# A change to a kernel

A Trainium2 kernel in raw Bass. Each change is traced through the code before it is run; then its result is given, and at the end why.

## The inputs

From the reference program:

~~~python
kernel_name = 'mk_xattn_ffn_d4_seqx_r4_f731e7'
~~~

The reference program's inputs, by name, type and shape:

~~~text
x: float32 [2, 1024, 256]
ctx_1024: float32 [2, 64, 256]
itok_BxS_8_8191: int32 [2, 1024]
itok_BxS2_1_8191: int32 [2, 64]
mask_BxSxS2_if1: int32 [2, 1024, 64]
L0_xattn_w_cq: float32 [256]
L0_xattn_b_cq: float32 []
L0_xattn_w_c: float32 [256]
L0_xattn_b_c: float32 []
L0_xattn_w_q: float32 [256]
L0_xattn_b_q: float32 []
L0_xattn_W_l: float32 [256, 1024]
L0_xattn_b_l: float32 [256]
L0_ffn_wqkv: float32 [2, 256, 1536]
L0_ffn_q_scale: float32 [2, 64]
L0_ffn_k_scale: float32 [2, 64]
L0_ffn_wo: float32 [2, 512, 256]
L0_ffn_ln_g: float32 [2, 256]
L0_ffn_ln_b: float32 [2, 256]
L0_ffn_w1: float32 [2, 256, 1364]
L0_ffn_b1: float32 [2, 1364]
L0_ffn_w2: float32 [2, 682, 256]
L0_ffn_b2: float32 [2, 256]
L1_ffn_w_router: float32 [8, 256]
L1_ffn_w_gate: float32 [512, 256]
L1_ffn_w_down: float32 [8, 256, 512]
L2_xattn_w_q: float32 [256, 256]
L2_xattn_b_q: float32 [256]
L2_xattn_w_k: float32 [256, 256]
L2_xattn_b_k: float32 [256]
L2_xattn_w_v: float32 [256, 256]
L2_xattn_b_v: float32 [256]
L2_xattn_w_o: float32 [256, 256]
L2_xattn_b_o: float32 [256]
L2_ffn_clip_x: float32 [1]
L2_ffn_clip_down: float32 [1]
L2_ffn_w_gate: float32 [704, 256]
L2_ffn_w_up: float32 [704, 256]
L2_ffn_w_down: float32 [256, 704]
L3_xattn_W_q: float32 [256, 256]
L3_xattn_W_k: float32 [256, 256]
L3_xattn_W_v: float32 [256, 256]
L3_xattn_W_o: float32 [256, 256]
L3_ffn_gate_w: float32 [256, 8]
L3_ffn_w1: float32 [8, 256, 512]
L3_ffn_w2: float32 [8, 512, 256]
~~~

## The kernel

This version passes the check below. Parts that the changes do not touch are left out, as marked.

~~~python
from contextlib import ExitStack
import numpy as np
import concourse.bass as bass
from concourse import mybir
ALU = mybir.AluOpType
ACT = mybir.ActivationFunctionType
AX = mybir.AxisListType
F32 = mybir.dt.float32
BF16 = mybir.dt.bfloat16
I32 = mybir.dt.int32
U32 = mybir.dt.uint32
P = 128
# ... lines 13 to 20 left out
class Signal:
    def __init__(self, sem):
        self.sem, self.base, self.per = sem, LIFT, 0
# ... lines 24 to 26 left out
    def at(self, turn, k=1):
        return turn * self.per + (self.base + k)
    def before(self, turn, k=1):
        return turn * self.per + (self.base + k - self.per)
    def close(self, turns=1):
        self.base += self.per * turns
class Chain:
    def __init__(self, sem):
        self.sem = sem
# ... lines 36 to 52 left out
class Signals:
    def __init__(self, new):
        self.ln_var = new("ln_var")
        self.ln_rstd = new("ln_rstd")
# ... lines 57 to 131 left out
        self.cT_kept = new("cT_kept")
# ... lines 133 to 206 left out
def stats_pool(e, p, it, b):
    s, k = e.s, it + b * TILES
    p.wait_ge(s.ln_var.sem, s.ln_var.at(it, b + 1))
    p.tensor_tensor(e.rstd[:, bass.ds(k, 1)], flat(e.mean_var[:, bass.ds(k, 1), 1:2]), e.neg_half[:, 0:1], ALU.pow)\
     .then_inc(s.ln_rstd.sem, 1)
# ... lines 212 to 223 left out
def group_stats_pool(e, p, g):
    s, own = e.s, slice(g * GROUP, (g + 1) * GROUP)
    p.wait_ge(s.ln_var.sem, s.ln_var.at(0, g + 1))
    p.tensor_tensor(e.rstd[:, own], e.mean_var[:, own, 1], e.neg_half[:, 0:GROUP], ALU.pow).then_inc(s.ln_rstd.sem, 1)
# ... lines 228 to 312 left out
    def __init__(self, e, ctx):
        sb = memory(e, ctx, "l0_xattn_in")
        self.w_l = sb("w_l", [P, 8, D])
        self.wcol = sb("wcol", [P, DCH, 3])
        self.b3 = sb("b3", [P, 3])
        self.b_l = sb("b_l", [P, D])
        super().__init__(e, "l0_xattn", ((self.w_l, "L0_W_l"), (self.wcol, "L0_w3"), (self.b3, "L0_b3")))
        self.rows = ((self.b_l, "L0_b_l"),)
        self.all += 16 * len(self.rows)
def prologue(e, following):
# ... lines 323 to 329 stand in the diff
                own = slice(g * GROUP, (g + 1) * GROUP)
# ... lines 331 to 337 stand in the diff
            load_ahead(e, sp, following)
            for to, of in following.rows:
                sp.dma_start(to[:], e.dram[of].broadcast_to((P, D))).then_inc(following.loaded, 16)
        @block.gpsimd
        def _(p):
            chain = e.chain["pool"]
            chain.begin(p)
            chain.link(p.memset(e.neg_half[:], -0.5))
            p.memset(e.ones[:], 1.0)
            for g in range(GROUPS):
# ... lines 348 to 359 left out
    end(1, s.ln_var, s.ln_rstd)
def l0_xattn(e, given, ffn):
    nc, s, d, ps = e.nc, e.s, e.dram, e.ps
    with ExitStack() as ctx:
# ... lines 364 to 375 left out
        uv = sb("uv", [P, 2, 2, D])
        uvT = sb("uvT", [P, 2, 4, P])
        top = sb("top", [P, BATCH])
        gtop = sb("gtop", [BATCH, 1])
        gtop_row = sb("gtop_row", [BATCH, P])
        ngtop = sb("ngtop", [P, BATCH])
        b_att = sb("b_att", [P, ALL_TILES])
        b_att_sum = sb("b_att_sum", [P, BATCH])
        rden = sb("rden", [P, BATCH])
        q2c = sb("q2c", [P, BATCH, DCH])
# ... lines 386 to 392 stand in the diff
            s.prep_psum.each(1)
            @block.tensor
            def _(pe):
                pe.wait_ge(given.loaded, given.all)
                for ch in range(DCH):
                    mm = pe.matmul(ps[0][0:1, 0:BATCH * CTX], wcol[:, ch, 2:3], e.ctxT[:, ch, :, :],
                                   start=ch == 0, stop=ch == DCH - 1)
                mm.then_inc(s.prep_psum.sem, 1)
            @block.vector
            def _(v):
# ... lines 403 to 406 left out
                dve.begin(v)
                dve.link(v.memset(q_bias[:], 0.0))
                dve.link(v.tensor_reduce(b_sum[:], b3[0:1, :], AX.X, ALU.add))
                v.wait_ge(s.prep_psum.sem, s.prep_psum.at(0))
                v.tensor_scalar(q_bias[0:1, :], ps[0][0:1, 0:BATCH * CTX], b_sum[0:1, 0:1], None, ALU.add)
        s.prep_psum.close()
        both = (s.c_kept, s.cT_kept, s.c_ready, s.cT_psum, s.cT_ready, s.scores_psum, s.max_ready, s.probsT_psum, s.probsT_ready,
                s.mix_ready, s.out_psum, s.x_done, s.bias_added)
        each = (s.probs_ready, s.mix_psum, s.mixT_psum, s.mixT_ready)
        begin(1, *both)
# ... lines 417 to 423 stand in the diff
                sp.dma_start(ffn.rot[:], d["rotary"]).then_inc(ffn.rot_loaded, 16)
                load_up(sp, ffn.w1, d["L0_w1"][0:1], ffn.w1_loaded)
            @block.tensor
            def _(pe):
                def transposes(it):
                    pe.wait_ge(s.c_ready.sem, s.c_ready.at(it))
                    pe.wait_ge(s.cT_ready.sem, s.cT_ready.before(it))
                    for b in range(BATCH):
                        for ch in range(DCH):
                            mm = pe.transpose(ps[C_BANK][:, (b * DCH + ch) * P:(b * DCH + ch + 1) * P], e.cs[:, b, ch * P:(ch + 1) * P], e.ident[:])
# ... lines 434 to 493 left out
            def _(act_):
                def copy_c(it):
                    act_.wait_ge(s.cT_psum.sem, s.cT_psum.at(it))
                    act_.wait_ge(s.scores_psum.sem, s.scores_psum.before(it))
                    act_.wait_ge(s.cT_kept.sem, s.cT_kept.before(it))
# ... lines 499 to 532 left out
            def _(v):
# ... lines 534 to 551 left out
                    v.wait_ge(s.mixT_psum.sem, s.mixT_psum.before(it, 2))
                    for b in range(BATCH):
                        v.wait_ge(s.mix_psum.sem, s.mix_psum.at(it, b + 1))
                        u = v.tensor_scalar(uv[:, b, 0, :], ps[MIX + b][:, 0:D], a_rec[:, b:b + 1], None, ALU.mult)
                    dve.link(u)
                    v.wait_ge(s.c_kept.sem, s.c_kept.at(it))
                    v.tensor_tensor(uv[:, :, 1, :], uv[:, :, 0, :], pair_of(c_all[:], it), ALU.mult).then_inc(s.mix_ready.sem, 1)
                def add(it):
                    v.wait_ge(s.out_psum.sem, s.out_psum.at(it))
                    v.wait_ge(s.bias_added.sem, s.bias_added.at(it))
# ... lines 562 to 567 stand in the diff
                    normal(three)
                    maxima(two)
                    mixed(one)
                def step(one, two, three, four):
                    if three is not None:
                        maxima(three)
                    if four is not None:
                        normal(four)
                    if two is not None:
                        mixed(two)
# ... lines 578 to 580 left out
            def _(p):
                with p.Fori(0, TILES) as it:
                    p.wait_ge(s.c_ready.sem, s.c_ready.at(it))
                    p.tensor_copy(pair_of(c_all[:], it), e.cs[:]).then_inc(s.c_kept.sem, 1)
                    p.tensor_tensor(pair_of(e.x[:], it), pair_of(e.x[:], it), b_l[:].unsqueeze(1).broadcast_to((P, BATCH, D)), ALU.add)\
                     .then_inc(s.bias_added.sem, 1)
                    p.wait_ge(s.cT_ready.sem, s.cT_ready.at(it))
                    p.tensor_copy(pair_of(cT_all[:], it), e.cT[:].rearrange("p b c n -> p b (c n)")).then_inc(s.cT_kept.sem, 1)
        end(TILES, *both, *each)
        s.max_ready.each(2)
        for n in (s.allreduce, s.maxima_turned, s.maximum_spread, s.probs_ready, s.mix_ready):
            n.each(1)
# ... lines 593 to 599 stand in the diff
                v.tensor_reduce(top[:], nmax[:].rearrange("p (b t) -> p b t", b=BATCH), AX.X, ALU.min, negate=True)\
                 .then_inc(s.max_ready.sem, 1)
                turned_maximum_dve(e, v, gtop[:], gtop_row[:], BATCH, 2)
                v.tensor_scalar(ngtop[:], ps[2][:, P:P + BATCH], -1.0, None, ALU.mult).then_inc(s.max_ready.sem, 1)
                v.wait_ge(s.sums_psum.sem, s.sums_psum.at(0, 1))
                v.tensor_copy(weighted[:], ps[1][:, 0:D]).then_inc(s.mix_ready.sem, 1)
                dve.link(v.reciprocal(rden[:], ps[0][:, 0:BATCH]))
                v.wait_ge(s.sums_psum.sem, s.sums_psum.at(0, 2))
                for b in range(BATCH):
                    dve.link(v.tensor_scalar(q2c[:, b, :], ps[3 + b][:, 0:DCH], rden[:, b:b + 1], 1.0 / SPREAD, ALU.mult, ALU.mult))
                for b in range(BATCH):
                    for ch in range(DCH):
                        v.scalar_tensor_tensor(w_c[:, b, ch, :], w_l[:, 6 + ch, :], q2c[:, b, ch:ch + 1],
                                               w_l[:, ch, :], ALU.mult, ALU.add)
            @block.scalar
            def _(act_):
                act_.wait_ge(s.max_ready.sem, s.max_ready.at(0, 2))
                for b in range(BATCH):
                    ex = nc.scalar.activation(b_att[:, b * TILES:(b + 1) * TILES], nmax[:, b * TILES:(b + 1) * TILES], ACT.Exp,
                                              bias=ngtop[:, b:b + 1], scale=-1.0, accum_out=b_att_sum[:, b:b + 1])
# ... lines 620 to 625 stand in the diff
                each = ALL_TILES // PARTS_OF_SUM
                for n in range(each):
                    for part in range(PARTS_OF_SUM):
                        k = part * each + n
                        mm = pe.matmul(ps[1][part * SPREAD:(part + 1) * SPREAD, 0:D], b_att[:, k:k + 1].broadcast_to((P, SPREAD)),
                                       c_all[:, k, :], start=n == 0, stop=n == each - 1, skip_group_check=True)
                mm.then_inc(s.sums_psum.sem, 1)
                pe.wait_ge(s.mix_ready.sem, s.mix_ready.at(0))
                for ch in range(DCH):
                    for b in range(BATCH):
                        own = slice(b * P // BATCH, (b + 1) * P // BATCH)
                        mm = pe.matmul(ps[3 + b][:, ch:ch + 1], weighted[own, ch * P:(ch + 1) * P], e.ones[own, 0:1],
                                       start=ch == 0, stop=True, skip_group_check=True)
                mm.then_inc(s.sums_psum.sem, 1)
        for n in (s.allreduce, s.maxima_turned, s.maximum_spread, s.probs_ready, s.sums_psum, s.max_ready, s.mix_ready):
            n.close()
# ... lines 642 to 648 stand in the diff
                    pe.wait_ge(s.ln_var.sem, s.ln_var.at(it - OUT_BANKS))
                    for b in range(BATCH):
                        for ch in range(DCH):
                            mm = pe.matmul(ps[2 + it % OUT_BANKS][:, b * D:(b + 1) * D], cT_all[:, it + b * TILES, ch * P:(ch + 1) * P],
                                           w_c[:, b, ch, :], start=ch == 0, stop=ch == DCH - 1, skip_group_check=True)
                    mm.then_inc(s.out_psum.sem, 1)
            @block.vector
            def _(v):
                dve.begin(v)
                for it in range(TILES):
# ... lines 659 to 670 left out
            def _(p):
# ... lines 672 to 681 left out
                for it in range(TILES):
                    p.wait_ge(s.ln_var.sem, s.ln_var.at(it))
                    p.tensor_tensor(e.rstd[:, it::TILES], e.mean_var[:, it::TILES, 1], e.neg_half[:, 0:BATCH], ALU.pow).then_inc(s.ln_rstd.sem, 1)
        end(TILES, *each)
HEADS, DH = 8, 64
# ... lines 687 to 709 left out
def l0_ffn(e, ffn):
    nc, s, d, ps = e.nc, e.s, e.dram, e.psum
    dve, act, pool = (e.chain[n] for n in ("dve", "act", "pool"))
    with ExitStack() as ctx:
# ... lines 714 to 744 left out
        h2 = sb("h2", [P, BATCH, D])
        h2T = sb("h2T", [P, DCH, BATCH, P])
        gate = sb("gate", [P, FCH, P])
        ff = sb("ff", [P, FCH, P])
        w1_loaded, rot_loaded = ffn.w1_loaded, ffn.rot_loaded
        turns = LAYERS * HALF
        four = (s.ys_ready, s.yT_psum, s.hT_ready, s.qk_psum, s.v_psum, s.sq_ready, s.v_ready, s.ss_ready, s.norm_ready, s.q_norm_ready,
                s.rot_ready, s.qkT_psum, s.qT_ready, s.kT_ready, s.rden_ready, s.rden_wide, s.mixed_psum, s.mix_ready, s.mixT_psum,
                s.mixT_ready, s.out_psum, s.y1_ready, s.shift_psum, s.shift_var, s.shift_rstd, s.h2_ready, s.h2T_psum,
                s.h2T_ready, s.y1b_ready, s.ffn_out, s.y_done)
# ... lines 755 to 760 stand in the diff
            def __init__(self, layer, i, q, opens=False, closes=False):
                self.opens, self.closes, self.q = opens and q < BATCH, closes, q
                self.layer, self.i, self.turn = layer, i, layer * HALF + i
                self.odd, self.b, self.k = q // 2, q % 2, q + 1
                self.t = i * 2 + self.odd
        Q, K = 0, 1
        Q_T, K_T = 0, 1
        SCORES, RDEN_T, MIXED, OUT, SHIFTED, H2_T = 2, 2, 3, 4, 4, 5
        V, HIDDEN, DOWN, Y_T = 6, (6, 7, 6), 7, 3
        def layers(engine, order, columns, first, step):
# ... lines 771 to 786 left out
                    one, two, three = (Item(layer, i, q, True) for q in range(3))
                    first(one)
                    step(None, None, one, two)
                    step(None, one, two, three)
            with engine.Fori(0, LAYERS - 1) as layer:
                turns_of(layer, False)
                with engine.Fori(HALF - 1, HALF) as i:
                    with engine.Fori(0, 1) as start:
                        turn(layer, i, (layer + 1, start), True)
            with engine.Fori(LAYERS - 1, LAYERS) as layer:
# ... lines 797 to 803 stand in the diff
                    first = layer * HALF
                    sp.wait_ge(s.rot_ready.sem, s.rot_ready.at(first, 0))
                    sp.dma_start(rot[:], d["rotary"]).then_inc(rot_loaded, 16)
                    sp.wait_ge(s.hid_psum.sem, s.hid_psum.at(first, 0))
                    load_up(sp, w1, d["L0_w1"][bass.ds(layer, 1)], w1_loaded)
            @block.gpsimd
            def _(p):
                def rstd_of(i, q):
                    m = Item(LAYERS - 1, i, q)
                    k = m.t + m.b * TILES
                    p.wait_ge(s.ln_var.sem, s.ln_var.at(i, m.k))
                    p.tensor_tensor(e.rstd[:, bass.ds(k, 1)], flat(e.mean_var[:, bass.ds(k, 1), 1:2]), e.neg_half[:, 0:1], ALU.pow)\
                     .then_inc(s.ln_rstd.sem, 1)
# ... lines 817 to 999 left out
            def _(a):
# ... lines 1001 to 1055 left out
                def gates(m, pair):
                    a.wait_ge(s.hid_psum.sem, s.hid_psum.at(m.turn, FPAIRS * (m.k - 1) + pair + 1))
                    a.wait_ge(s.ff_ready.sem, s.ff_ready.at(m.turn, FPAIRS * (m.k - 2) + pair + 1))
                    for j in (2 * pair, 2 * pair + 1):
                        col, of = 2 * DCH + FCH + j, (2 * (j % 2) + 1) * P
                        if j < FCH - 1:
                            g = nc.scalar.activation(gate[:, j, :], ps[:, HIDDEN[pair], of:of + P], ACT.Gelu, bias=cols[:, col:col + 1])
                        else:
                            g = nc.scalar.activation(gate[0:LAST, j, :], ps[GATE_UNITS, HIDDEN[pair], 2 * P:3 * P], ACT.Gelu,
                                                     bias=cols[GATE_UNITS, col:col + 1])
                    g.then_inc(s.gate_ready.sem, 1)
# ... lines 1067 to 1072 stand in the diff
                        if now.opens and now.q == 0:
                            norm_columns(now)
                        probs(now)
                    if new:
                        squares(new)
                    if now:
                        copy_pT(now)
                    if new:
                        copy_v(new)
                    if now:
# ... lines 1083 to 1097 left out
            def _(v):
# ... lines 1099 to 1217 left out
                    v.wait_ge(s.ffn_out.sem, s.ffn_out.at(m.turn, m.k))
                    v.wait_ge(s.y1b_ready.sem, s.y1b_ready.at(m.turn, m.k))
                    to = e.x if m.closes else y
                    v.tensor_tensor(tile_of(to, m.t, m.b), ps[:, DOWN, 0:D], y1b[:, m.b, :], ALU.add).then_inc(s.y_done.sem, 1)
                def stats_of(i, q):
                    m = Item(LAYERS - 1, i, q)
                    k = m.t + m.b * TILES
                    v.wait_ge(s.y_done.sem, s.y_done.at(m.turn, m.k))
                    dve.link(v.memset(e.bn[:, m.b, :], 0.0))
                    dve.link(v.bn_stats(e.bn[:, m.b, :], tile_of(e.x, m.t, m.b)))
# ... lines 1228 to 1233 stand in the diff
                        v.tensor_copy(mask_even[:, i, :], mask32[:, min(i, 1), :])
                def step(old, now, new, after):
                    if now:
                        maxima(now)
                        copy_pT(now, 0)
                        reciprocals(now)
                        copy_pT(now, 1)
                    if new and new.opens and new.q == 0 and new.closes:
                        tables(new.layer)
                    if new:
# ... lines 1244 to 1275 left out
        end(HALF, s.ln_var, s.ln_rstd)
# ... lines 1277 to 1283 left out
def l1_xattn(e, *following):
    nc, s, ps = e.nc, e.s, e.ps
    dve = e.chain["dve"]
    with ExitStack() as ctx:
        sb = memory(e, ctx, "l1_xattn")
        first_mask = sb("first_mask", [P, CTX])
        mask = sb("causal", [P, TILES, CTX], BF16)
        a = sb("a", [P, BATCH, CTX])
        den = sb("a_den", [P, BATCH])
        rec = sb("a_rec", [P, BATCH])
        nmax = sb("nmax", [P, BATCH])
        aT = sb("aT", [P, P])
# ... lines 1296 to 1302 stand in the diff
                load_ahead(e, sp, *following)
            @block.tensor
            def _(pe):
                pe.wait_ge(s.mask_ready.sem, s.mask_ready.at(0))
                def transposes(it):
                    for b in range(BATCH):
                        transpose_c(e, pe, it, b, b)
                def scores(it):
                    for b in range(BATCH):
                        pe.wait_ge(s.cT_ready.sem, s.cT_ready.at(it, b + 1))
# ... lines 1313 to 1369 left out
            def _(v):
# ... lines 1371 to 1382 left out
                         .then_inc(s.max_ready.sem, 1)
                def reciprocals(it):
                    for b in range(BATCH):
                        v.wait_ge(s.probs_ready.sem, s.probs_ready.at(it, b + 1))
                        v.reciprocal(rec[:, b:b + 1], den[:, b:b + 1]).then_inc(s.mix_ready.sem, 1)
                def add(it):
                    for b in range(BATCH):
                        v.wait_ge(s.mix_ready.sem, s.mix_ready.at(it, b + 1))
                        v.wait_ge(s.mix_psum.sem, s.mix_psum.at(it, b + 1))
                        dve.link(v.scalar_tensor_tensor(tile_of(e.x, it, b), ps[6 + b][:, 0:D], rec[:, b:b + 1],
# ... lines 1393 to 1398 stand in the diff
                def step(now, new, after):
                    reciprocals(now)
                    if new is not None:
                        maxima(new)
                    if after is not None:
                        normal(after)
                    add(now)
                turns_of_tiles(v, dve, first, step)
            @block.gpsimd
            def _(p):
# ... lines 1409 to 1455 left out
def route(e, ctx, stage, given, plan, n_tiles, w_gate=None, spare=None):
# ... lines 1457 to 1498 left out
    if not dropping:
        filled = sb("filled", [P, E8, ALL_TILES])
        ends = sb("ends", [P, 2, E8])
        base = sb("base", [P, E8])
        past = sb("past", [P, n_tiles, E8])
        expert_f = sb("expert_f", [P, n_tiles])
    LOGITS, SUMS, PLACES, HIDDEN = 2, 3, 4, 5
    HBANKS = 3
    table_rows = plan.table.rearrange("(t p) d -> p t d", p=P)
    begin(ALL_TILES, s.c_ready, s.hidden_psum, s.hidden_ready)
# ... lines 1509 to 1515 stand in the diff
                sp.wait_ge(s.ones_set.sem, s.ones_set.at(0))
                for g in range(GROUPS):
                    sp.dma_start(plan.in_pairs[:, g * ITEMS // GROUPS:(g + 1) * ITEMS // GROUPS, :],
                                 rows[:, ALL_TILES:ALL_TILES + ITEMS // (2 * GROUPS), :].rearrange("p t (a d) -> p (t a) d", d=D))\
                      .then_inc(plan.cleared, 16)
                for g in range(PAIRS):
                    sp.wait_ge(s.hidden_ready.sem, s.hidden_ready.at(0, 2 * g + 2))
                    sp.dma_start(table_rows[:, 2 * g:2 * g + 2, :], rows[:, 2 * g:2 * g + 2, :]).then_inc(plan.table_kept, 16)
            else:
                for g in range(PAIRS):
# ... lines 1526 to 1590 left out
        def _(v):
            dve.begin(v)
            v.wait_ge(s.ln_rstd.sem, s.ln_rstd.base)
# ... lines 1594 to 1651 left out
            else:
                dve.link(v.tensor_tensor(filled[:], count.unsqueeze(2).broadcast_to((P, E8, ALL_TILES)),
                                         const[:, of_p][:, 0:ALL_TILES].unsqueeze(1).broadcast_to((P, E8, ALL_TILES)), ALU.is_gt))
                dve.link(v.tensor_reduce(base[:], filled[:], AX.X, ALU.add))
                dve.link(v.tensor_copy(ends[:, 0, :], base[:]))
# ... lines 1657 to 1661 left out
                dve.link(v.tensor_tensor(base[:], ends[:, at, :], base[:], ALU.subtract))
                dve.link(v.tensor_scalar(base[:], base[:], float(P), None, ALU.mult))
                dve.link(v.tensor_tensor(rank[:], rank[:], base[:].unsqueeze(1).broadcast_to((P, ALL_TILES, E8)), ALU.add))
# ... lines 1665 to 1821 left out
            cp = v.tensor_copy(ffn.d_row[:], ps[self.BANK + 1][:, 0:D])
        cp.then_inc(s.up_w_ready.sem, 1)
def shared_hidden_experts(e, ctx, stage, plan, w_down, quantiser):
    nc, s, ps = e.nc, e.s, e.ps
    n_tiles, rows, pairs = DROPPING_TILES, plan.rows, plan.pairs
    hT = memory(e, ctx, stage)("hT", [P, 2, MCH, P])
    gathered = [e.dma_sem(f"{stage}_gathered{t}") for t in range(n_tiles)]
    scattered = e.dma_sem(f"{stage}_scattered")
    OUT = 3
    SCALED_FROM, CLIPPED_FROM, TURNED_FROM = 1, 4, 11
# ... lines 1832 to 1838 stand in the diff
            def gather(t):
                p.indirect_dma_start(rows[:, t, :], None, plan.table, bass.IndirectOffsetOnAxis(ap=plan.token[:, t:t + 1], axis=0))\
                 .then_inc(gathered[t], 16)
            p.wait_ge(plan.table_kept, 16 * PAIRS)
            p.wait_ge(plan.cleared, 16 * GROUPS)
            for t in range(HIDDEN_AHEAD):
                gather(t)
            for t in range(n_tiles):
                if t + HIDDEN_AHEAD < n_tiles:
                    gather(t + HIDDEN_AHEAD)
# ... lines 1849 to 1900 left out
def own_experts(e, ctx, stage, plan, n_tiles, up_weight, down_weight):
# ... lines 1902 to 1905 left out
    c_all, rows, pairs, expert_of, token, to_pair = plan.c_all, plan.rows, plan.pairs, plan.expert_of, plan.token, plan.to_pair
    row = sb("row", [P, WIDTH, D])
    rowT = sb("rowT", [P, WIDTH, DCH, P])
    upT = sb("upT", [P, WIDTH, MCH, P])
    y = sb("y", [P, WIDTH, D])
    per = DCH * MOE_HID // D
    up_w = c_all[:, 0:WIDTH * per, :].rearrange("p (j a) d -> p j (a d)", j=WIDTH)
    gathered = [e.dma_sem(f"{stage}_gathered{j}") for j in range(WIDTH)]
    scattered = [e.dma_sem(f"{stage}_scattered{j}") for j in range(WIDTH)]
    three = (s.row_copied, s.rowT_psum, s.rowT_ready, s.up_psum, s.upT_ready, s.down_psum, s.y_copied, s.up_w_ready, s.y_free)
# ... lines 1916 to 1922 stand in the diff
                p.indirect_dma_start(rows[:, t, :], None, plan.table, bass.IndirectOffsetOnAxis(ap=token[:, t:t + 1], axis=0))\
                 .then_inc(gathered[t % WIDTH], 16)
            def gather_behind(t):
                turn, j = divmod(t, WIDTH)
                if t + WIDTH < n_tiles:
                    p.wait_ge(s.row_copied.sem, s.row_copied.at(turn, j + 1))
                    gather(t + WIDTH)
            def landed(t):
                p.wait_ge(scattered[t % WIDTH], 16 * (t // WIDTH + 1))
                p.sem_inc(s.y_free.sem, 1)
# ... lines 1933 to 2025 left out
                    copy_weights(after)
            v.wait_ge(plan.table_kept, 16 * PAIRS)
            pipeline(v, dve, turns, WIDTH, Slots, first, step)
    end(turns, *three)
def experts_return(e, stage, plan, back, with_stats):
    nc, s = e.nc, e.s
    dve, pool = e.chain["dve"], e.chain["pool"]
    returned = [e.dma_sem(f"{stage}_returned{t}") for t in range(TILES)]
    begin(1, s.x_done)
    if with_stats:
# ... lines 2036 to 2042 stand in the diff
                sp.dma_start(back.rearrange("p (b t c) d -> p b t (c d)", b=BATCH, c=CHOICES)[:, :, t, :],
                             plan.in_pairs.rearrange("p (b t c) d -> p b t (c d)", b=BATCH, c=CHOICES)[:, :, t, :]).then_inc(returned[t], 16)
            if not with_stats:
                for t in range(TILES):
                    sp.wait_ge(s.x_done.sem, s.x_done.at(t))
                    sp.dma_start(by_batch(e.out)[:, :, t, :], by_batch(e.x[:])[:, :, t, :]).then_inc(e.stored, 16)
                sp.wait_ge(e.stored, TILES * 16)
        @block.gpsimd
        def _(p):
            def first_choice(t):
# ... lines 2053 to 2055 left out
            def rstd(g):
# ... lines 2057 to 2060 left out
                p.tensor_tensor(by_batch(e.rstd[:].unsqueeze(2))[:, :, two, 0], var, e.neg_half[:, 0:2 * BATCH].rearrange("p (b t) -> p b t", b=BATCH),
                                ALU.pow).then_inc(s.ln_rstd.sem, 1)
# ... lines 2063 to 2102 left out
    if with_stats:
        end(TILES, s.ln_var, s.gate_ready, s.bias_added)
        end(TILES // 2, s.ln_rstd)
# ... lines 2106 to 2120 left out
    def __init__(self, e, ctx, name, biased, before=None):
# ... lines 2122 to 2141 left out
def cross_attention(e, name, biased, sink, given, *following):
    nc, s, ps = e.nc, e.s, e.ps
    dve, pool = e.chain["dve"], e.chain["pool"]
    with ExitStack() as ctx:
# ... lines 2146 to 2176 left out
            of_slope = nc.dram_tensor("slope_parts", (PARTS, BH, CTX), BF16).ap()
            of_key = nc.dram_tensor("key_parts", (PARTS, BH, CTX), BF16).ap()
            parts_stored, rows_loaded = e.dma_sem("parts_stored"), e.dma_sem("rows_loaded")
        once = (s.prep_ready, s.norm_ready, s.kT_ready, s.v_ready) + (() if biased else (s.ones_set,))
        two = (s.c_ready, s.cT_psum, s.cT_ready, s.scores_psum, s.max_ready, s.probs_ready, s.rden_ready, s.scaled, s.probsT_psum, s.probsT_ready,
               s.mixT_psum, s.mixT_ready, s.out_psum, s.x_done, s.ln_var, s.ln_rstd,
               s.q_psum, s.q_ready) + ((s.bias_added,) if biased else ())
        begin(1, *once)
        begin(2, s.prep_psum, *two)
        CQ, MO, SCORES, PROBS_T, KEYS, VALUES = 0, 1, 2, 6, 6, 7
# ... lines 2187 to 2193 stand in the diff
                if not biased:
                    sp.wait_ge(s.prep_ready.sem, s.prep_ready.at(0))
                    for to, of in ((of_query, query_parts), (of_slope, slope_parts), (of_key, key_parts)):
                        sp.dma_start(to.rearrange("i r n -> r i n"), of[:]).then_inc(parts_stored, 16)
                    sp.wait_ge(s.ones_set.sem, s.ones_set.at(0))
                    sp.wait_ge(parts_stored, 3 * 16)
                    for at in (0, P // 2):
                        for j in range(PARTS):
                            own = slice(at + PARTS * j, at + PARTS * (j + 1))
                            sp.dma_start(query_rows[own].rearrange("i t p -> i (t p)"), of_query.rearrange("i t p -> i (t p)"))\
# ... lines 2204 to 2319 left out
                    act_.wait_ge(s.out_psum.sem, s.out_psum.before(m.it, m.k))
                    nc.scalar.copy(flat(oT[:, m.b, :, :]), ps[MO][:, 0:D]).then_inc(s.mixT_ready.sem, 1)
                def step(behind):
                    behind(exp, 3)
                    behind(copy_probsT, 4)
                    behind(copy_c, 1)
                    behind(copy_oT, 4)
                    behind(normal, 0)
                    behind(copy_qT, 1)
                each_tile(step)
# ... lines 2330 to 2335 stand in the diff
                        for i in range(PARTS):
                            dve.link(v.tensor_copy(parts[:, i, :], of))
                            if i < PARTS - 1:
                                dve.link(v.tensor_tensor(left, of, parts[:, i, :], ALU.subtract))
                                of = left
                    v.wait_ge(given.loaded, given.all)
                    dve.link(v.tensor_copy(pos_f[0:ALL_TILES, :], query_pos[:]))
                    in_parts(query_parts, pos_f[0:ALL_TILES, :], rest[0:ALL_TILES, :])
                    dve.link(v.tensor_scalar(slope_f[:], slopes[:].broadcast_to((BH, CTX)), -1.0, None, ALU.mult))
                    in_parts(slope_parts, slope_f[:], rest[:, 0:CTX])
# ... lines 2346 to 2416 left out
            def _(p):
# ... lines 2418 to 2429 left out
                def rstd(m):
# ... lines 2431 to 2433 left out
                    p.tensor_tensor(e.rstd[:, k:k + 1], e.mean_var[:, k, 1:2], e.neg_half[:, 0:1], ALU.pow).then_inc(s.ln_rstd.sem, 1)
# ... lines 2435 to 2446 left out
def l2_ffn(e, ffn, *following):
# ... lines 2448 to 2450 left out
    with ExitStack() as ctx:
# ... lines 2452 to 2455 left out
        all_one = sb("all_one", [1, 1])
        all_row = sb("all_row", [1, P])
        xs = sb("xs", [P, 2])
        hmax = sb("hmax", [P, TILES])
        c_all = sb("c_all", [P, ALL_TILES, D])
        h = sb("h", [P, QCH, ALL_TILES, P])
        gsc = sb("gsc", [P, 2, QCH])
        x_magic = w_gu[:, 0:2 * BATCH, :].rearrange("p (n b) d -> p n b d", b=BATCH)
        quantised = sb("quantised", [P, 4 * QCH * P], BF16)
        xq = quantised[:, 0:2 * BATCH * D].rearrange("p (n b d) -> p n b d", n=2, b=BATCH)
# ... lines 2466 to 2472 stand in the diff
            @block.tensor
            def _(pe):
                turned_maximum_pe(e, pe, one[:], all_row[:], 1, 0)
# ... lines 2476 to 2481 stand in the diff
                dve.link(v.tensor_reduce(amax[:], c_all[:], AX.X, ALU.max, apply_absolute_value=True))
                v.tensor_reduce(one[:], amax[:], AX.X, ALU.max).then_inc(s.max_ready.sem, 1)
                turned_maximum_dve(e, v, all_one[:], all_row[:], 1, 0)
                dve.link(v.tensor_scalar(xs[:, 0:1], ps[0][:, P:P + 1], sig[:, 0:1], None, ALU.mult))
                v.reciprocal(xs[:, 1:2], xs[:, 0:1])
                v.tensor_scalar(flat(gsc[:]), gu_scale[:], xs[:, 0:1], None, ALU.mult)
            @block.gpsimd
            def _(p):
                p.memset(h[:, QCH - 1, :, :], 0.0)
        end(1, s.max_ready, s.maxima_turned, s.maximum_spread, s.allreduce)
        class Pair:
            def __init__(self, at, n):
                self.it, self.slot, self.turn, self.k = at * 2 + n, n, at, n + 1
            def of(self, buf):
                return buf.rearrange("p (b t) n -> p b t n", b=BATCH)[:, :, bass.ds(self.it, 1), :].rearrange("p b t n -> p b (t n)")
        def pairs(engine, order, first, step):
            pipeline(engine, order, TILES // 2, 2, Pair, first, step)
# ... lines 2499 to 2505 stand in the diff
                    pe.wait_ge(s.c_ready.sem, s.c_ready.at(m.turn, m.k))
                    pe.wait_ge(s.cT_ready.sem, s.cT_ready.before(m.turn, m.k))
                    for b in range(BATCH):
                        for ch in range(DCH):
                            mm = pe.matmul(ps[m.slot][:, (b * DCH + ch) * P:(b * DCH + ch + 1) * P], xq[:, m.slot, b, ch * P:(ch + 1) * P],
                                           e.ident_bf[:], start=(b, ch) == (0, 0), stop=True, skip_group_check=True)
                    mm.then_inc(s.cT_psum.sem, 1)
                def hidden(m):
                    pe.wait_ge(s.cT_ready.sem, s.cT_ready.at(m.turn, m.k))
                    for j in range(QCH):
# ... lines 2516 to 2581 left out
            def _(p):
                def rounded(m):
                    p.wait_ge(s.clipped.sem, s.clipped.at(m.turn, m.k))
                    p.wait_ge(s.cT_psum.sem, s.cT_psum.before(m.turn, m.k))
                    p.tensor_tensor(xq[:, m.slot, :, :], x_magic[:, m.slot, :, :], magic[:].unsqueeze(2).broadcast_to((P, BATCH, D)), ALU.subtract).then_inc(s.c_ready.sem, 1)
                def first(new, after):
                    rounded(new)
                    rounded(after)
                def step(now, new, after):
                    if after:
                        rounded(after)
# ... lines 2593 to 2599 stand in the diff
                v.tensor_reduce(one[:], hmax[:], AX.X, ALU.max).then_inc(s.max_ready.sem, 1)
                turned_maximum_dve(e, v, all_one[:], all_row[:], 1, 0)
                dve.link(v.tensor_scalar(xs[:, 0:1], ps[0][:, P:P + 1], sig[:, 1:2], None, ALU.mult))
                v.reciprocal(xs[:, 1:2], xs[:, 0:1])
                v.tensor_scalar(d_row[:], d_row[:], xs[:, 0:1], None, ALU.mult)
            @block.tensor
            def _(pe):
                turned_maximum_pe(e, pe, one[:], all_row[:], 1, 0)
        end(1, s.max_ready, s.maxima_turned, s.maximum_spread, s.allreduce)
        FOUR = 4
        h_magic = w_gu[:, 0:FOUR * QCH // 2, :].rearrange("p (s j) d -> p s (j d)", s=FOUR).rearrange("p s (j n) -> p s j n", n=P)
        hq = quantised[:].rearrange("p (s j n) -> p s j n", s=FOUR, n=P)
        out = c_all[:, 0:FOUR, :]
        class Quarter:
            def __init__(self, turn, n):
                self.turn, self.slot, self.k = turn, n, n + 1
                self.it, self.b = turn * (FOUR // BATCH) + n // BATCH, n % BATCH
        def quarters(engine, order, first, step):
# ... lines 2618 to 2624 stand in the diff
                    act_.wait_ge(s.hidden_ready.sem, s.hidden_ready.before(m.turn, m.k))
                    nc.scalar.activation(h_magic[:, m.slot, :, :], h[:, :, bass.ds(m.it + m.b * TILES, 1), :].rearrange("p j t n -> p j (t n)"),
                                         ACT.Identity, scale=xs[:, 1:2], bias=magic[:, 0:1]).then_inc(s.scaled.sem, 1)
                def rounded(m):
                    act_.wait_ge(s.clipped.sem, s.clipped.at(m.turn, m.k))
                    act_.wait_ge(s.out_psum.sem, s.out_psum.before(m.turn, m.k))
                    nc.scalar.activation(hq[:, m.slot, :, :], h_magic[:, m.slot, :, :], ACT.Identity, bias=less_magic[:, 0:1])\
                      .then_inc(s.hidden_ready.sem, 1)
                def first(one, two, three):
                    scale(one)
# ... lines 2635 to 2679 left out
            def _(p):
                with p.Fori(0, ALL_TILES // FOUR) as turn:
                    for n in range(FOUR):
# ... lines 2683 to 2685 left out
                        p.tensor_tensor(e.rstd[:, bass.ds(k, 1)], flat(e.mean_var[:, bass.ds(k, 1), 1:2]), e.neg_half[:, 0:1], ALU.pow)\
                         .then_inc(s.ln_rstd.sem, 1)
# ... lines 2688 to 2700 left out
def rotary():
# ... lines 2702 to 2705 left out
    base = (half + one(0.4 * DH)) / one(1.4 * DH)
    scale = base[None] ** ((t - SEQ // 2) / one(P // 2))[:, None]
# ... lines 2708 to 2742 left out
    own, before, none = np.where(k <= q, 0, MASKED), np.where(k >= q, 0, MASKED), np.full((P, P), MASKED)
# ... lines 2744 to 2786 left out
~~~

## The check

Each version is built for the chip and then run in the instruction-level simulator with its race detector on. The run must end, and the outputs must be finite and agree with the reference within bounds. A version can fail by a data race, a semaphore race, a deadlock, NaN or inf, wrong values, a read of memory that it has not written, or a refusal by the build. The simulator fills memory that was never written with NaN and refuses most reads of bytes that still belong to an earlier tile.

## Change 1, to the kernel above

~~~diff
--- before.py
+++ after.py
@@ -323,7 +323,7 @@
     nc, s, d = e.nc, e.s, e.dram
     begin(GROUPS, s.ln_var, s.ln_rstd)
     x_loaded = [e.dma_sem(f"x_loaded{g}") for g in range(GROUPS)]
-    with nc.Block() as block:
+    with nc.Block(no_gpsimd_drain=True) as block:
         @block.sync
         def _(sp):
             for g in range(GROUPS):
@@ -331,7 +331,7 @@
                 sp.dma_start(e.x[:, own, :], d["x"][:, own, :]).then_inc(x_loaded[g], 16)
             for one in e.signals:
                 sp.sem_inc(one.sem, LIFT)
-    with nc.Block() as block:
+    with nc.Block(no_gpsimd_drain=True) as block:
         @block.sync
         def _(sp):
             load(e, sp, (e.ident, "ident"), (e.ctxT, "ctxT"), (e.ctxT2, "ctxT2"), (e.ctx_tok, "ctx_tok"))
@@ -386,7 +386,7 @@
         weighted = sb("weighted", [P, D])
         w_c = sb("w_c", [P, BATCH, DCH, D])
         dve, act, pool = (e.chain[n] for n in ("dve", "act", "pool"))
-        with nc.Block() as block:
+        with nc.Block(no_gpsimd_drain=True) as block:
             @block.sync
             def _(sp):
                 load_ahead(e, sp, ffn)
@@ -417,7 +417,7 @@
         begin(2, *each)
         C_BANK, SCORES, MIX, MIX_T, OUT, PROBS_T = 0, 1, 2, 4, 6, 7
         pair_of = lambda buf, it: buf.rearrange("p (b t) n -> p b t n", b=BATCH)[:, :, bass.ds(it, 1), :].rearrange("p b t n -> p b (t n)")
-        with nc.Block() as block:
+        with nc.Block(no_gpsimd_drain=True) as block:
             @block.sync
             def _(sp):
                 sp.dma_start(ffn.last_gates[GATE_UNITS, :, :], d["L0_cols"][0:LAST]).then_inc(ffn.gates_loaded, 16)
@@ -562,6 +562,7 @@
                     x = pair_of(e.x[:], it)
                     v.tensor_tensor(x, ps[OUT].rearrange("p (b n) -> p b n", b=BATCH), x, ALU.add).then_inc(s.x_done.sem, 1)
                 def first(one, two, three):
+                    v.wait_ge(s.ln_rstd.sem, s.ln_rstd.base)
                     normal(one)
                     normal(two)
                     maxima(one)
@@ -593,7 +594,7 @@
         s.sums_psum.each(2)
         SPREAD = 32
         PARTS_OF_SUM = P // SPREAD
-        with nc.Block() as block:
+        with nc.Block(no_gpsimd_drain=True) as block:
             @block.vector
             def _(v):
                 dve.begin(v)
@@ -620,6 +621,7 @@
                 ex.then_inc(s.probs_ready.sem, 1)
             @block.tensor
             def _(pe):
+                pe.wait_ge(s.cT_kept.sem, s.cT_kept.base)
                 turned_maximum_pe(e, pe, top[:], gtop_row[:], BATCH, 2)
                 pe.wait_ge(s.probs_ready.sem, s.probs_ready.at(0))
                 pe.matmul(ps[0][:, 0:BATCH], e.ones[:], b_att_sum[:], start=True, stop=True)
@@ -642,7 +644,7 @@
         each = (s.out_psum, s.ln_var, s.ln_rstd)
         begin(1, *each)
         OUT_BANKS = 4
-        with nc.Block() as block:
+        with nc.Block(no_gpsimd_drain=True) as block:
             @block.tensor
             def _(pe):
                 for it in range(TILES):
@@ -755,6 +757,7 @@
         begin(4, *four)
         begin(16, s.scores_psum, s.bias_ready, s.probs_ready, s.probsT_psum)
         begin(8, s.pT_act, s.pT_dve)
+        prepared = s.ln_rstd.base
         begin(4, s.ln_var, s.ln_rstd)
         begin(4 * FPAIRS, s.hid_psum, s.gate_ready, s.ff_ready)
         class Item:
@@ -797,7 +800,7 @@
                 turns_of(layer, True)
                 with engine.Fori(HALF - 1, HALF) as i:
                     turn(layer, i, None, closes=True)
-        with nc.Block() as block:
+        with nc.Block(no_gpsimd_drain=True) as block:
             @block.sync
             def _(sp):
                 with sp.Fori(1, LAYERS) as layer:
@@ -1067,6 +1070,7 @@
                 def load_table(func):
                     act.link(nc.scalar.activation(unused[:], zero, func))
                 def first(new):
+                    a.wait_ge(s.ln_rstd.sem, prepared)
                     copy_hT(new)
                 def step(old, now, new, after):
                     if now:
@@ -1228,6 +1232,7 @@
                     dve.link(v.bn_aggr(e.mv[:, m.b, :], e.bn[:, m.b, :]))
                     v.tensor_tensor(flat(e.mean_var[:, bass.ds(k, 1), :]), e.mv[:, m.b, :], e.zero_eps[:], ALU.add).then_inc(s.ln_var.sem, 1)
                 def first(new):
+                    v.wait_ge(s.ln_rstd.sem, prepared)
                     take_y(new)
                     v.wait_ge(ffn.loaded, ffn.all)
                     for i in range(HALF):
@@ -1296,7 +1301,7 @@
         two = (s.c_ready, s.cT_psum, s.cT_ready, s.scores_psum, s.max_ready, s.probs_ready, s.mix_psum, s.mix_ready, s.ln_var, s.ln_rstd)
         begin(2, *two)
         begin(1, s.probsT_psum, s.probsT_ready, s.mask_ready)
-        with nc.Block() as block:
+        with nc.Block(no_gpsimd_drain=True) as block:
             @block.sync
             def _(sp):
                 load(e, sp, (first_mask, "causal"))
@@ -1393,6 +1398,7 @@
                                                         tile_of(e.x, it, b), ALU.mult, ALU.add))
                         stats_dve(e, v, it, b)
                 def first(new, after):
+                    v.wait_ge(s.ln_rstd.sem, s.ln_rstd.base)
                     normal(new)
                     normal(after)
                     maxima(new)
@@ -1509,7 +1515,7 @@
     begin(PAIRS, s.cT_psum, s.cT_ready)
     begin(1, s.ones_set, s.logits_psum, s.max_ready, s.probs_ready, s.routed, s.sums_psum, s.prep_psum)
     begin(2, s.placed)
-    with nc.Block() as block:
+    with nc.Block(no_gpsimd_drain=True) as block:
         @block.sync
         def _(sp):
             if dropping:
@@ -1832,7 +1838,7 @@
     dve = e.chain["dve"]
     begin(1, s.rowT_psum, s.rowT_ready, s.down_psum, s.y_copied)
     quantiser.begin()
-    with nc.Block() as block:
+    with nc.Block(no_gpsimd_drain=True) as block:
         @block.gpsimd
         def _(p):
             quantiser.constants(p)
@@ -1916,7 +1922,7 @@
     begin(WIDTH, *three)
     def expert(engine, m):
         return engine.value_load(expert_of[0:1, bass.ds(m.turn * WIDTH + m.j, 1)], min_val=0, max_val=EXPERTS - 1)
-    with nc.Block() as block:
+    with nc.Block(no_gpsimd_drain=True) as block:
         @block.gpsimd
         def _(p):
             def gather(t):
@@ -2036,7 +2042,7 @@
         begin(1, s.ln_var, s.ln_rstd, s.gate_ready, s.bias_added)
     by_batch = lambda a: a.rearrange("p (b t) d -> p b t d", b=BATCH)
     of_choice = lambda t, c: back.rearrange("p (b t c) d -> p b t c d", b=BATCH, c=CHOICES)[:, :, t, c, :]
-    with nc.Block() as block:
+    with nc.Block(no_gpsimd_drain=True) as block:
         @block.sync
         def _(sp):
             for t in range(TILES):
@@ -2187,7 +2193,7 @@
         def each_tile(step):
             for n in range(ALL_TILES + AHEAD):
                 step(lambda op, behind: op(Tile((n - behind) // BATCH, (n - behind) % BATCH)) if 0 <= n - behind < ALL_TILES else None)
-        with nc.Block() as block:
+        with nc.Block(no_gpsimd_drain=True) as block:
             @block.sync
             def _(sp):
                 load_ahead(e, sp, *following)
@@ -2330,6 +2336,7 @@
             @block.vector
             def _(v):
                 dve.begin(v)
+                v.wait_ge(s.ln_rstd.sem, s.ln_rstd.base)
                 v.scalar_tensor_tensor(less_mean[:], e.mean_var[:, :, 0], -1.0, e.rstd[:], ALU.mult, ALU.mult).then_inc(s.norm_ready.sem, 1)
                 if not biased:
                     def in_parts(parts, of, left):
@@ -2466,7 +2473,7 @@
         xqT = quantised[:, 2 * BATCH * D:4 * BATCH * D].rearrange("p (n b c t) -> p n b c t", n=2, b=BATCH, c=DCH)
         gate = w_gu[:, 2 * BATCH:2 * BATCH + QCH, :]
         begin(1, s.max_ready, s.maxima_turned, s.maximum_spread, s.allreduce)
-        with nc.Block() as block:
+        with nc.Block(no_gpsimd_drain=True) as block:
             @block.sync
             def _(sp):
                 load_ahead(e, sp, *following)
@@ -2476,6 +2483,7 @@
             @block.vector
             def _(v):
                 dve.begin(v)
+                v.wait_ge(s.ln_rstd.sem, s.ln_rstd.base)
                 for k in range(ALL_TILES):
                     c = v.tensor_scalar(c_all[:, k, :], e.x[:, k, :], e.mean_var[:, k, 0:1], e.rstd[:, k:k + 1], ALU.subtract, ALU.mult)
                 dve.link(c)
@@ -2499,7 +2507,7 @@
         two = (s.scaled, s.clipped, s.c_ready, s.cT_psum, s.cT_ready, s.h_max)
         begin(2, *two)
         begin(2 * QCH, s.hidden_psum, s.gate_done, s.hidden_ready)
-        with nc.Block() as block:
+        with nc.Block(no_gpsimd_drain=True) as block:
             @block.tensor
             def _(pe):
                 def transposes(m):
@@ -2593,7 +2601,7 @@
                 pairs(p, e.chain["pool"], first, step)
         end(TILES // 2, *two, s.hidden_psum, s.gate_done, s.hidden_ready)
         begin(1, s.max_ready, s.maxima_turned, s.maximum_spread, s.allreduce)
-        with nc.Block() as block:
+        with nc.Block(no_gpsimd_drain=True) as block:
             @block.vector
             def _(v):
                 dve.begin(v)
@@ -2618,7 +2626,7 @@
             pipeline(engine, order, ALL_TILES // FOUR, FOUR, Quarter, first, step, depth=4)
         four = (s.scaled, s.clipped, s.hidden_ready, s.out_psum, s.ln_var, s.ln_rstd)
         begin(FOUR, *four)
-        with nc.Block() as block:
+        with nc.Block(no_gpsimd_drain=True) as block:
             @block.scalar
             def _(act_):
                 def scale(m):
~~~

### Trace

1. Inventory, in diff order. "Block" means the constructor gains `no_gpsimd_drain=True`.
- Prologue, two blocks: x loads with `LIFT`; then idents, `neg_half`, `ones`, group stats.
- l0_xattn prep block, main block.
- l0_xattn main, vector `first`: adds a wait on `ln_rstd` at `base`.
- l0_xattn maximum block, plus a PE wait on `cT_kept` at `base`.
- l0_xattn output block.
- l0_ffn: `prepared = s.ln_rstd.base`; block; scalar and vector `first` wait for `prepared`.
- l1_xattn: block; vector `first` waits on `ln_rstd` at `base`.
- route, shared_hidden_experts, own_experts, experts_return: blocks only.
- cross_attention: block; vector waits on `ln_rstd` before `less_mean`.
- l2_ffn: four blocks; one vector wait on `ln_rstd` in the first.
No shape, buffer, bank or tag changes.

2. What is removed. By its name the flag drops Pool's drain at the end of a block. The builder's code is not printed, so the working assumption is that Pool still meets the others at the block's end but its last instructions may be in flight. The question per boundary: which Pool results are read, or overwritten, and which buffers that Pool still reads are overwritten, in a later block with no semaphore from Pool? The Trainium skill's GPSIMD page says each core starts instruction N+1 as soon as it finishes its share of N, and that completion gates whatever waits on the semaphore and does not hold back the next Pool instruction. An increment on a Pool compute instruction therefore shows that earlier Pool compute instructions are done, because completion needs all eight cores and each works in order; it orders nothing for an engine that does not wait, itself or through another engine.

3. The count in the new waits. `at(turn, k)` is `turn * per + base + k`; `close` adds `per * turns`. Prologue: `begin(GROUPS, ...)`, increments at k = 1..GROUPS, then `end(1, ...)`, so `base` = LIFT + GROUPS, the value after the last `group_stats_pool`. A wait at `base` means every earlier increment has landed. In l1_xattn `begin(2, *two)` comes first; the printed `Signal` moves `base` only in `close`, and the existing route line `v.wait_ge(s.ln_rstd.sem, s.ln_rstd.base)` has the same form after `begin`. Besides SP's `sem_inc` of LIFT, which lies ahead of the first block's barrier, only Pool increments `ln_rstd` in the printed lines, so no rival increment meets the wait. Can it deadlock? Pool's increments, and the waits ahead of them in its queue, all lie in earlier blocks: no cycle.

4. Prologue into l0_xattn. Pool leaves `rstd`, `neg_half`, `ones`. `neg_half` is read by Pool only. The prep block reads `wcol`, `ctxT`, `b3`: none from Pool. In the main block vector `normal` reads `rstd`, and `first` now waits first. PE transposes follow `c_ready`. `ones` is read by PE in `pe.matmul(ps[0][:, 0:BATCH], e.ones[:], ...)` in the maximum block, after the `cT_kept` wait; the memset precedes those Pool copies in the queue. Ordered.

5. Main into maximum block. Pool per trip: `c_all` copy (`c_kept`), `x` bias (`bias_added`), `cT_all` copy (`cT_kept`). TILES trips give `cT_kept` = base + 1 through base + TILES; `end(TILES, *both, ...)` moves `base` to the last. The PE wait therefore covers trip 0, a middle trip and the last. PE reads `c_all[:, k, :]` afterwards in this block and `cT_all` in the next. Vector reads neither in the maximum block: it touches `nmax`, `ps`, `weighted`, `w_c`. The last trip's `e.x` write is covered by `add`, which waits `bias_added`. The copy still reading `e.cT` has no overwriter before PE's wait and the following barrier.

6. Could the new PE wait sit too early in its stream and stall? It asks for increments of the previous block whose inputs, `cT_ready`, came from that block too. PE has already left that block. No cycle.

7. Output block into l0_ffn. The last printed Pool op is the `pow` into `rstd`, at `it` = TILES-1. `begin(1, *each)` and `end(TILES, *each)` put `base` at the last increment; `prepared` saves it before `begin(4, ...)`. Vector and scalar both wait before their first work. Pool lines 672 to 681 are left out; they stand before the `pow` loop, so the wait covers them for those two engines. PE's first work follows vector's or scalar's signals as far as printed. SP writes `rot` and `w1` only from layer 1 on, behind `rot_ready` and `hid_psum`.

8. l0_ffn into l1_xattn. Pool's `rstd_of` waits for `ln_var` of the last item, which follows `y_done`. Vector's `first` waits before `normal`. Could SP's `load(e, sp, (first_mask, ...))` land in memory reused while Pool still reads it? The printed trailing op touches `e.rstd`, `e.mean_var`, `e.neg_half`, which lie outside the stage's memory. Other Pool lines are left out.

9. l1_xattn into route: the vector already waits on `ln_rstd` at `base` before its work. Route into the expert stages: the Pool lines of route are left out, so whether Pool's last op there feeds the next block cannot be told. In the printed expert lines, gathers wait `plan.table_kept` and `plan.cleared`, and `landed` waits `scattered[...]` before `y_free`; those are DMA semaphores, waited explicitly, not supplied by a drain.

10. experts_return into cross_attention. Pool's last printed op is `rstd(g)` with `ln_rstd`; `end(TILES // 2, s.ln_rstd)` counts it. Vector waits at `base` before `less_mean` and signals `norm_ready` afterwards. Does scalar `normal` read `rstd` on its own? Its lines are left out; `norm_ready` is the signal that exists for it. In the final form without stats, SP waits `x_done` and `e.stored`.

11. cross_attention into l2_ffn: `c_all` is formed from `rstd` after the added wait. The other engines of that block work from `one` and `all_row`.

12. l2_ffn first block into second: `p.memset(h[:, QCH - 1, :, :], 0.0)` carries no increment and only the drain followed it. This is the sharpest place. Who writes or reads `h` next? The `h` values come from `hidden`, where PE waits `cT_ready.at`, after `cT_psum`, after `transposes`, which waits `c_ready.at(m.turn, m.k)`. `c_ready` comes from Pool's `rounded`, queued behind the memset. At turn 0, k = 1 the increment already implies the memset is finished by step 2, so writes to the last chunk and the maxima after them are ordered.

13. The remaining l2_ffn boundaries. Pool's last `rounded` reads `x_magic` in `w_gu` and writes `xq` in `quantised`; the last block overwrites both as `h_magic` and `hq`. PE waited `c_ready` for that last pair before its transposes and then passed the barrier, so both accesses are over. The last block's `rstd` is met by the next cross_attention's vector wait.

14. Weighing. Each printed Pool result that crosses a block has a wait or a dependency chain. The riskiest new access is the write into `h[:, QCH - 1]` beside the unsignalled memset, closed by `pe.wait_ge(s.c_ready.sem, s.c_ready.at(m.turn, m.k))`. What remains is the unprinted Pool code of route and l0_ffn, which would show as a data race. The forecast is a pass.

Verdict before the run: it passes the check (chance of passing: 75 in 100).

### Result

The version passed the check. It also gave the right result on a Trainium2 chip.

## Why change 1 passed

A near version failed with a data race:

~~~text
RaceCondition: Single-core race (core 0)
READ(l0_xattn_cT_all) without proper synchronization with prior op WRITE(l0_xattn_cT_all) which is Pool instruction #35, but this READ is only synchronized with Pool instructions through #34.
Prior Instruction I-918 :  PL TensorCopy out=[dt.float32@l0_xattn_cT_all_set:R[Pool_tmp_919][[4096, 128], [2048, 2], [1, 256]]] in=[dt.float32@cT_set:[[512, 128], [1, 512]]]  update:S[cT_kept]++1
[cut]
~~~

From that version to this one:

~~~diff
--- before.py
+++ after.py
@@ -622,4 +622,5 @@
             @block.tensor
             def _(pe):
+                pe.wait_ge(s.cT_kept.sem, s.cT_kept.base)
                 turned_maximum_pe(e, pe, top[:], gtop_row[:], BATCH, 2)
                 pe.wait_ge(s.probs_ready.sem, s.probs_ready.at(0))
@@ -757,4 +758,5 @@
         begin(16, s.scores_psum, s.bias_ready, s.probs_ready, s.probsT_psum)
         begin(8, s.pT_act, s.pT_dve)
+        prepared = s.ln_rstd.base
         begin(4, s.ln_var, s.ln_rstd)
         begin(4 * FPAIRS, s.hid_psum, s.gate_ready, s.ff_ready)
@@ -1069,4 +1071,5 @@
                     act.link(nc.scalar.activation(unused[:], zero, func))
                 def first(new):
+                    a.wait_ge(s.ln_rstd.sem, prepared)
                     copy_hT(new)
                 def step(old, now, new, after):
@@ -1230,4 +1233,5 @@
                     v.tensor_tensor(flat(e.mean_var[:, bass.ds(k, 1), :]), e.mv[:, m.b, :], e.zero_eps[:], ALU.add).then_inc(s.ln_var.sem, 1)
                 def first(new):
+                    v.wait_ge(s.ln_rstd.sem, prepared)
                     take_y(new)
                     v.wait_ge(ffn.loaded, ffn.all)
@@ -1395,4 +1399,5 @@
                         stats_dve(e, v, it, b)
                 def first(new, after):
+                    v.wait_ge(s.ln_rstd.sem, s.ln_rstd.base)
                     normal(new)
                     normal(after)
@@ -2332,4 +2337,5 @@
             def _(v):
                 dve.begin(v)
+                v.wait_ge(s.ln_rstd.sem, s.ln_rstd.base)
                 v.scalar_tensor_tensor(less_mean[:], e.mean_var[:, :, 0], -1.0, e.rstd[:], ALU.mult, ALU.mult).then_inc(s.norm_ready.sem, 1)
                 if not biased:
@@ -2478,4 +2484,5 @@
             def _(v):
                 dve.begin(v)
+                v.wait_ge(s.ln_rstd.sem, s.ln_rstd.base)
                 for k in range(ALL_TILES):
                     c = v.tensor_scalar(c_all[:, k, :], e.x[:, k, :], e.mean_var[:, k, 0:1], e.rstd[:, k:k + 1], ALU.subtract, ALU.mult)
~~~

The place where the near version broke is the hand-over of `cT_all` out of the l0_xattn main block. Pool's last operation in each trip is `p.tensor_copy(pair_of(cT_all[:], it), ...)` with `.then_inc(s.cT_kept.sem, 1)`. PE later reads `cT_all[:, it + b * TILES, ...]` in the output block. With `no_gpsimd_drain=True`, the block's end no longer covers that last copy.

The near version carries the flag but lacks `pe.wait_ge(s.cT_kept.sem, s.cT_kept.base)`. Its message names exactly that write: `out=[dt.float32@l0_xattn_cT_all_set...]`, `update:S[cT_kept]++1`, Pool instruction #35, with the READ synchronized only through #34. In program order the operation before the copy is the bias addition, so #34 is likely that one, reached through `bias_added`, which vector waits for in `add`. The message as printed, which is cut, does not name the reader; it is likely PE's output matmul.

The added line makes PE wait for the value after the last trip, since `end(TILES, *both, *each)` has moved `base` there. The rule that decides is in the Trainium skill's GPSIMD page: completion gates whatever waits on the instruction's semaphore, and in the near version, without Pool's drain, PE does not wait on it. The message confirms that the block's end, without Pool's drain, does not order the later read behind that copy.

The other waits in the near diff are all on `ln_rstd` and guard other hand-overs, mostly of `rstd`; what happens without each of them is not run.

The trace in hindsight. The forecast was right. Step 5 decided it, naming the wait and the last trip.
False: step 11, "other engines of that block work from `one` and `all_row`": Pool runs `p.memset(h[:, QCH - 1, :, :], 0.0)` and SP runs `load_ahead`. Too broad: step 9, "gathers wait `plan.table_kept` and `plan.cleared`": printed only for shared_hidden_experts; own_experts prints a vector wait on `table_kept`. Step 7, "only from layer 1 on", holds for l0_ffn's block, which the step is about; l0_xattn's SP loads `ffn.rot` and `ffn.w1` earlier.
Too narrow: step 14 names only route and l0_ffn as unprinted Pool code, but Pool lines of l1_xattn, experts_return and cross_attention are left out too.
Step 3's LIFT + GROUPS recounts correctly.
Resting on left-out lines or a guess: step 2's block-end assumption, 4 (vector `normal`, the other readers of `ones`), 7 (PE), 8, 9 (route), 10 (scalar `normal`), 12 (the writers of `h`), 13 (stage order). The pass settles the checker's doubts on these; the message supports step 2.

To carry over. When a block's Pool drain is removed, list each buffer that Pool's compute last writes or reads in the block and find, for its reader or overwriter in any later block with no Pool drain between, a wait, its own or through another engine, on the semaphore of that Pool operation or of a later Pool compute operation, as `cT_kept` covers `c_all` and `ones` for PE in the maximum block here; a wait on an earlier Pool operation leaves the last one uncovered.
